# A change to a kernel

A Trainium2 kernel in Tile. Each change is traced through the code before it is run; then its result is given, and at the end why.

## The inputs

The reference program's inputs, by name, type and shape:

~~~text
x: float32 [3125, 256]
src: int32 [53125]
dst: int32 [53125]
edge_attr_3: float32 [53125, 3]
edge_type_8: int32 [53125]
L0_gnn_Wl1: float32 [256, 256]
L0_gnn_Wr1: float32 [256, 256]
L0_gnn_att1: float32 [4, 64]
L0_gnn_b1: float32 [256]
L0_gnn_Wl2: float32 [256, 256]
L0_gnn_Wr2: float32 [256, 256]
L0_gnn_att2: float32 [1, 256]
L0_gnn_b2: float32 [256]
L0_ffn_W_fx: float32 [256, 512]
L0_ffn_b_fx: float32 [512]
L0_ffn_W_x: float32 [256, 512]
L0_ffn_b_x: float32 [512]
L0_ffn_W_slice: float32 [64, 64]
L0_ffn_b_slice: float32 [64]
L0_ffn_W_q: float32 [64, 64]
L0_ffn_W_k: float32 [64, 64]
L0_ffn_W_v: float32 [64, 64]
L0_ffn_W_out: float32 [512, 256]
L0_ffn_b_out: float32 [256]
L0_ffn_temperature: float32 [1, 8, 1, 1]
L1_gnn_weight: float32 [8, 256, 256]
L1_gnn_h_bias: float32 [256]
L1_gnn_loop_weight: float32 [256, 256]
L1_ffn_W_gat: float32 [256, 16]
L1_ffn_att_src: float32 [4, 4]
L1_ffn_att_dst: float32 [4, 4]
L1_ffn_b_gat: float32 [16]
L1_ffn_ln_gamma: float32 [16]
L1_ffn_ln_beta: float32 [16]
L1_ffn_W1: float32 [4, 256, 512]
L1_ffn_b1: float32 [4, 512]
L1_ffn_W2: float32 [4, 512, 256]
L1_ffn_b2: float32 [4, 256]
L1_ffn_edge_index: int32 [2, 65536]
L2_gnn_W1: float32 [256, 256]
L2_gnn_b1: float32 [256]
L2_gnn_W2: float32 [256, 256]
L2_gnn_b2: float32 [256]
L2_ffn_router_w: float32 [32, 256]
L2_ffn_router_b: float32 [32]
L2_ffn_W1: float32 [32, 256, 64]
L2_ffn_b1: float32 [32, 64]
L2_ffn_W2: float32 [32, 64, 256]
L2_ffn_b2: float32 [32, 256]
L3_gnn_W: float32 [256, 256]
L3_gnn_a_src: float32 [8, 32]
L3_gnn_a_dst: float32 [8, 32]
L3_gnn_edge_W: float32 [256, 3]
L3_gnn_edge_b: float32 [256]
L3_gnn_bias: float32 [256]
L3_ffn_Wg: float32 [256, 8]
L3_ffn_bg: float32 [8]
L3_ffn_W1: float32 [8, 256, 1024]
L3_ffn_b1: float32 [8, 1024]
L3_ffn_W2: float32 [8, 1024, 256]
L3_ffn_b2: float32 [8, 256]
~~~

## The kernel

This version passes the check below. Parts that the changes do not touch are left out, as marked.

~~~python
import itertools
import math
from contextlib import ExitStack
from types import SimpleNamespace
import concourse.bass as bass
import concourse.tile as tile
from concourse import mybir
from concourse._compat import with_exitstack
from concourse.masks import make_identity
F32 = mybir.dt.float32
BF16 = mybir.dt.bfloat16
I32 = mybir.dt.int32
AF = mybir.ActivationFunctionType
ALU = mybir.AluOpType
AX = mybir.AxisListType
PSUM = bass.MemoryType.PSUM
DRAM = bass.MemoryType.DRAM
P = 128
D = 256
KD = D // P
N = 3125
NT = (N + P - 1) // P
NP = NT * P
# ... lines 24 to 33 left out
def parts(tc, a, k, X, XNT):
    nc = tc.nc
    dram, ident, ident_b, lane, ones = k.dram, k.ident, k.ident_b, k.lane, k.ones
    def row(ap, n, pool, name):
        t = pool.tile([P, n], F32, name=name)
        nc.sync.dma_start(t, bass.AP(tensor=ap.tensor, offset=ap.offset, ap=[[0, P], [1, n]]))
        return t
# ... lines 41 to 52 left out
    def root_from(s, v, r, least):
        nc.vector.tensor_scalar_max(s, s, least)
        nc.vector.reciprocal(r, s)
        nc.vector.tensor_mul(r, r, v)
        nc.vector.tensor_add(s, s, r)
        nc.vector.tensor_scalar(s, s, 0.5, least, op0=ALU.mult, op1=ALU.max)
        nc.vector.reciprocal(r, s)
# ... lines 60 to 70 left out
        with tc.tile_pool(name="ln", bufs=1) as lp:
            xn = into if into is not None else lp.tile([P, NT, D], F32, name="xn")
# ... lines 73 to 95 left out
        rec = keep.tile([parts, J, words], F32, name=name + "_rec0")
        rec_i = rec.bitcast(I32)
        s_i = sp.tile([parts, J], I32, name="s_i")
        d_i = sp.tile([parts, J], I32, name="d_i")
# ... lines 100 to 106 left out
        nc.vector.tensor_single_scalar(t_i, d_i, 7, op=ALU.logical_shift_right)
        w_f = sp.tile([parts, J], F32, name="w_f")
        nc.vector.tensor_copy(w_f, t_i)
        past = sp.tile([parts, J], F32, name="past")
        nc.vector.tensor_scalar(past, d_i, float(N), None, op0=ALU.is_ge)
        nc.vector.scalar_tensor_tensor(w_f, past, 1000.0, w_f, op0=ALU.mult, op1=ALU.add)
# ... lines 113 to 121 left out
        before = sp.tile([P, P], F32, name="before")
# ... lines 123 to 140 left out
        nc.vector.tensor_scalar(pos, w_f, float(NT), DROPPED, op0=ALU.is_ge, op1=ALU.mult)
# ... lines 142 to 151 left out
        nc.gpsimd.iota(tile_no, pattern=[[1, TW]], base=0, channel_multiplier=0,
                       allow_small_or_imprecise_dtypes=True)
# ... lines 154 to 186 left out
        src, dst = a["L1_ffn_edge_index"][0], a["L1_ffn_edge_index"][1]
# ... lines 188 to 196 left out
        rec, pos_i, win = (keep.tile(list(d.shape), d.dtype, name=f"route_{n}")
                           for n, d in zip(("rec0", "pos", "win"), k.route))
# ... lines 199 to 211 left out
    def gather(pool, table, width, idx, name="g"):
        g = pool.tile([P, width], F32, name=name)
        gather.last = nc.gpsimd.indirect_dma_start(out=g, out_offset=None, in_=table,
                                                  in_offset=bass.IndirectOffsetOnAxis(ap=idx, axis=0))
        return g
    def one_hot(pool, rec, t):
        oh = pool.tile([P, P], F32, name="oh")
# ... lines 219 to 297 left out
    def sum_edges(T, rec, win, table, idx_word, acc, width, count=False):
# ... lines 299 to 315 left out
        oh = pool.tile([P, s.shape[1], E], F32, name=name)
        at = pool.tile([P, s.shape[1]], F32, name=name + "_at")
        nc.vector.tensor_tensor(oh, s, spread(best, [P, s.shape[1], E]), ALU.not_equal)
        nc.vector.scalar_tensor_tensor(oh, oh, 1000.0, iota_e, op0=ALU.mult, op1=ALU.add)
# ... lines 320 to 324 left out
        nc.gpsimd.iota(iota_e, pattern=[[0, NT], [1, E]], base=0, channel_multiplier=0,
                       allow_small_or_imprecise_dtypes=True)
        return iota_e
    def top2_gates(pool, s, E, iota_e=None):
# ... lines 329 to 349 left out
        st = pool.tile([E, NP], F32, name=name)
# ... lines 351 to 395 left out
            wlr = gp.tile([P, KD, 2 * D], F32, name="wlr")
# ... lines 397 to 458 left out
        PR = H // 2
# ... lines 460 to 528 left out
            at = sc.tile([P, PR, C], F32, name="at")
# ... lines 530 to 593 left out
        R = 8
# ... lines 595 to 627 left out
    def gat_gates(gc, O, hg, tmp, rows, iota_e=None):
        H, C = 4, 4
        HC, n = H * C, O.shape[1]
        S = [P, n, HC]
# ... lines 632 to 735 left out
        E, H = 32, 64
        PR = E // 2
# ... lines 738 to 783 left out
    def layer_gat_attr(rec, win, T):
# ... lines 785 to 788 left out
        with tc.tile_pool(name="ac", bufs=1) as ac:
# ... lines 790 to 798 left out
            M = ac.tile([P, NT, H], F32, name="M")
# ... lines 800 to 820 left out
                    att = pool.tile([4, P], F32, name="att")
# ... lines 822 to 843 left out
    def layer_moe():
        E = 8
        with tc.tile_pool(name="fc", bufs=1) as fc:
# ... lines 847 to 849 left out
            with tc.tile_pool(name="fps", bufs=2, space=PSUM) as fps:
# ... lines 851 to 857 left out
def general(tc, a, out, k):
    nc = tc.nc
    with tc.tile_pool(name="gconst", bufs=1) as const:
        X = const.tile([P, NT, D], F32, name="X")
# ... lines 862 to 876 left out
        deg = const.tile([P, NT], F32, name="deg")
        rec, win, T = f.sort_edges("edges", const, a["src"], a["dst"], 125, main_extra)
# ... lines 879 to 892 left out
E = 53125
EP = 125
EJ = E // EP
RW = 6
C4 = 4
def profile():
# ... lines 899 to 903 left out
    for g in range(NT):
        d = 1
        while True:
            tail = max(1.0 - sum(p[:d]), 0.0)
            c = N * tail
# ... lines 909 to 913 left out
KS = profile()
OFF = [sum(KS[:g]) for g in range(NT)]
TOT = sum(KS)
DC = KS[0] + 3
GD = 20
BATCH = 5
RJ = 512
RQ = N // 25
R1W = 568
R1S = R1W + 16
RC = 16
RSUB = 144
R2W = 520
KR = [n - 1 for n in KS]
OFFR = [sum(KR[:g]) for g in range(NT)]
TOTR = sum(KR)
# ... lines 930 to 936 stand in the diff
    return nc.gpsimd.indirect_dma_start(out=out_, out_offset=None, in_=table, in_offset=index(idx))
def scatter(tc, group, table, idx, in_, **bounds):
    s = tc.nc.gpsimd.indirect_dma_start(out=table, out_offset=index(idx), in_=in_, in_offset=None, **bounds)
    tc.declare_no_dep(s.ins, group=group, reason="each node has a row of its own")
    tc.add_to_no_dep_group(group, s.ins)
def pipeline(tc, seq, bufs, lead, fetch, steps, tail, beside=None, pace=2):
    at = SimpleNamespace(fetched=0, step=0, live=0, tails=[])
    n = len(seq)
    def turn():
        for _ in range(2):
# ... lines 947 to 951 left out
        if at.step < at.fetched or at.fetched == n:
            for j, step in enumerate(steps):
# ... lines 954 to 961 left out
        for t in list(at.tails):
            done = next(t, None)
# ... lines 964 to 972 left out
    ET = mybir.EngineType
    with tc.manual_schedule(engines={ET.PE, ET.Activation, ET.DVE}):
        with tc.manual_schedule(engines={ET.Pool, ET.SP}):
# ... lines 976 to 979 left out
def with_scores(nc, pool, w, att_r, H, name):
    C = D // H
    t = pool.tile([P, KD, D], F32, name=name)
    for k in range(KD):
        v = w[:, k, :].rearrange("p (h c) -> p h c", h=H)
        tv = t[:, k, :].rearrange("p (h c) -> p h c", h=H)
        nc.vector.tensor_mul(tv, v[:, :, :C], att_r.rearrange("p (h c) -> p h c", h=H))
        nc.vector.tensor_reduce(v[:, :, C:], tv, AX.X, ALU.add)
        nc.vector.tensor_scalar(v[:, :, C:], v[:, :, C:], 0.6, None, op0=ALU.mult)
def norm_stats(nc, f, pool, xs, name):
    n = len(xs)
    st = pool.tile([P, n, 6], F32, name=name + "_st")
    mv = pool.tile([P, n, 2], F32, name=name + "_mv")
    for i, x in enumerate(xs):
        nc.vector.bn_stats(st[:, i, :], x)
        nc.vector.bn_aggr(mv[:, i, :], st[:, i, :])
    var = pool.tile([P, n], F32, name=name + "_var")
    nc.vector.tensor_scalar_add(var, mv[:, :, 1], 1e-5)
    return mv, f.root(pool, var, [P, n], 1e-12, name)
# ... lines 999 to 1005 left out
def by_degree(tc, k, pool, psum, name, cls, total, slots, record, table, bad, ranks=None, into=None):
    nc = tc.nc
    R, M = cls.shape[0], cls.shape[1]
    cls_f = pool.tile([P, DC], F32, name="cls_f")
    nc.gpsimd.iota(cls_f, pattern=[[1, DC]], base=0, channel_multiplier=0, allow_small_or_imprecise_dtypes=True)
    before = pool.tile([P, P], F32, name="before")
# ... lines 1012 to 1016 left out
    S = [R, DC, M]
    oh = pool.tile(S, F32, name="oh0")
# ... lines 1019 to 1063 left out
        for _ in range(4):
            yield 0
def turned_round(nc, k, pool, psum, rank_i, record, into, first):
    R, M = rank_i.shape[0], rank_i.shape[1]
# ... lines 1068 to 1095 left out
    ps = psum(5 * NT)
# ... lines 1097 to 1109 left out
        at = pool.tile([P, 1], F32, name="tr_p")
        nc.gpsimd.iota(at, pattern=[[0, 1]], base=g * P, channel_multiplier=1, allow_small_or_imprecise_dtypes=True)
        nc.vector.scalar_tensor_tensor(at, at, float(first), at, op0=ALU.is_ge, op1=ALU.mult)
        nc.vector.tensor_tensor(into_i[:, g, 0:1], into_i[:, g, 0:1], at, ALU.add)
    yield 0
def route_keys(tc, a, k, pool, bad):
    nc = tc.nc
    k.keys_d = k.dram.tile([P, RJ + P], I32, name="keys_d")
    k.route_n = k.dram.tile([P, 1], F32, name="route_n")
    key = pool.tile([P, RJ + P], I32, name="rk")
    s_i = pool.tile([P, RJ], I32, name="rk_s")
    d_i = pool.tile([P, RJ], I32, name="rk_d")
    u = pool.tile([P, RJ], I32, name="rk_u")
    for t, i in ((s_i, 0), (d_i, 1)):
        nc.sync.dma_start(t, a["L1_ffn_edge_index"][i].rearrange("(p j) -> p j", j=RJ))
    nc.gpsimd.iota(u, pattern=[[0, RJ // P], [1, P]], base=0, channel_multiplier=0)
    nc.gpsimd.iota(key[:, RJ : RJ + RQ + 1], pattern=[[-25, RQ + 1]], base=3400, channel_multiplier=0)
    nc.vector.memset(key[:, RJ + RQ + 1 :], 0)
    here = pool.tile([P, RJ], F32, name="rk_h")
    nc.vector.tensor_scalar(here, d_i, float(N), None, op0=ALU.is_lt)
    n = pool.tile([P, 1], F32, name="rk_n")
    nc.vector.tensor_reduce(n, here, AX.X, ALU.add)
    nc.sync.dma_start(k.route_n, n)
    nc.vector.tensor_scalar(bad, n, float(R1W - RQ - 1), None, op0=ALU.is_gt)
    nc.vector.tensor_scalar(d_i, d_i, 3200.0, -1.0, op0=ALU.min, op1=ALU.mult)
    nc.vector.tensor_scalar(key[:, :RJ], d_i, 3400.0, None, op0=ALU.add)
    nc.vector.tensor_single_scalar(key, key, 19, op=ALU.logical_shift_left)
    nc.vector.tensor_scalar_min(s_i, s_i, N - 1)
    nc.vector.tensor_single_scalar(s_i, s_i, 7, op=ALU.logical_shift_left)
    nc.vector.tensor_tensor(s_i, s_i, u, ALU.bitwise_or)
    nc.vector.tensor_tensor(key[:, :RJ], key[:, :RJ], s_i, ALU.bitwise_or)
    nc.vector.memset(u, 2 ** 19 - 1)
    nc.vector.tensor_tensor(key[:, RJ : RJ + RQ + 1], key[:, RJ : RJ + RQ + 1], u[:, : RQ + 1], ALU.bitwise_or)
    nc.sync.dma_start(k.keys_d, key)
# ... lines 1144 to 1149 left out
            nc.vector.match_replace(out=keys, in_to_replace=top, in_values=keys, imm_value=-1.0)
            yield 0
def marks(nc, sorted_, marks_, n, at):
    for c in list(range(0, n - 8, 8)) + [n - 8]:
        nc.vector.max_index(out=at[:, c : c + 8], in_max=marks_[:, c : c + 8], in_values=sorted_)
        yield 0
def prologue(tc, a, k):
# ... lines 1157 to 1163 stand in the diff
            tc.tile_pool(name="prp", bufs=1, space=PSUM) as prp, \
            tc.tile_pool(name="prq", bufs=2, space=PSUM) as prq:
        d_i = pr.tile([EP, EJ], I32, name="d_i")
        nc.sync.dma_start(d_i, a["dst"].rearrange("(p j) -> p j", j=EJ))
        nx = pr.tile([EP - 1, 1], I32, name="nx")
# ... lines 1169 to 1251 stand in the diff
        nc.vector.memset(ends[:, EJ - 1 :], 1.0)
        nc.vector.tensor_tensor(ends[:, : EJ - 1], d_i[:, 1:], d_i[:, :-1], ALU.is_gt)
        nc.vector.tensor_tensor(ends[: EP - 1, EJ - 1 :], nx, d_i[: EP - 1, EJ - 1 :], ALU.is_gt)
        nc.vector.tensor_tensor(ends, ends, own, ALU.is_gt)
# ... lines 1256 to 1294 stand in the diff
    q = ctx.enter_context(tc.tile_pool(name="q", bufs=1))
# ... lines 1296 to 1312 stand in the diff
    live = q.tile([P, TOT], F32, name="live")
    slot = q.tile([P, KS[0]], F32, name="slot")
    nc.gpsimd.iota(slot, pattern=[[1, KS[0]]], base=0, channel_multiplier=0,
                   allow_small_or_imprecise_dtypes=True)
    zeros = q.tile([P, W1], F32, name="zeros")
    nc.vector.memset(zeros, 0.0)
    zero = zeros[0:1, :D]
    def pid(g):
        return PRi[:, g, 0:1]
    def table_of(name, width, rows=NP + 1):
        t = dram.tile([rows, width], F32, name=name)
        nc.sync.dma_start(t[NP : NP + 1, :], zero[:, :width])
        return t
    def batches():
        return [range(b, b + BATCH) for b in range(0, NT, BATCH)]
    def to_columns(pool, psum, x, into, plus=0.0):
        ps = psum.tile([P, KD, P], F32, name="tps", bufs=2)
        for c in range(KD):
            nc.tensor.transpose(ps[:, c, :], x[:, c * P : (c + 1) * P], ident)
        nc.scalar.activation(into, ps, AF.Copy, bias=plus)
    def norm_pieces(pool, psum, gs, into=None, then=()):
        n = len(gs)
        st = pool.tile([P, n, 6], F32, name="ln_st")
        mv = pool.tile([P, n, 2], F32, name="ln_mv")
        var, s_, r = (pool.tile([P, n], F32, name="ln_" + k_) for k_ in ("var", "s", "r"))
        for i, g in enumerate(gs):
            nc.vector.bn_stats(st[:, i, :], X[:, g, :])
# ... lines 1340 to 1345 left out
        xns, pss = {}, {}
        def scaled(g):
            i = g - gs[0]
            xns[g] = into[:, g, :] if into is not None else pool.tile([P, D], F32, name="xn")
            nc.vector.tensor_scalar(xns[g], X[:, g, :], mv[:, i, 0:1], r[:, i : i + 1],
                                    op0=ALU.subtract, op1=ALU.mult)
# ... lines 1352 to 1360 left out
        for _ in norm_pieces(pool, psum, gs, into):
# ... lines 1362 to 1373 left out
    def expert_places(pool, psum, ohs, n_exp, rows, T, pos_i, real=None):
        M = NT * len(ohs)
        S = [P, n_exp, M]
        oh = pool.tile(S, F32, name="pl_oh")
# ... lines 1378 to 1385 left out
        before = pool.tile([P, P], F32, name="pl_before")
# ... lines 1387 to 1399 left out
        n_f = pool.tile([P, n_exp], F32, name="pl_nf")
# ... lines 1401 to 1403 left out
        base = pool.tile([P, n_exp], F32, name="pl_base")
# ... lines 1405 to 1417 left out
        TW = -(-T // WG) * WG
        tile_no = pool.tile([1, TW], F32, name="pl_no")
        nc.gpsimd.iota(tile_no, pattern=[[1, TW]], base=0, channel_multiplier=0,
                       allow_small_or_imprecise_dtypes=True)
        past = pool.tile([1, TW, n_exp], F32, name="pl_past")
# ... lines 1423 to 1437 left out
        nc.gpsimd.iota(lane_p, pattern=[[0, 1]], base=0, channel_multiplier=1, allow_small_or_imprecise_dtypes=True)
        ps = psum.tile([P, 3 * n], F32, name="sb_ps", bufs=1)
# ... lines 1440 to 1479 left out
    def weigh(pool, psum, g, L, H, tiles, own=0, exps=None, bias=None):
        K = KS[g]
# ... lines 1482 to 1489 left out
        E = L
        if H == 4:
            E = exps(g, K * H).rearrange("p (k h) -> p k h", h=H)
# ... lines 1493 to 1504 left out
        held = []
# ... lines 1506 to 1511 left out
        todo = list(zip(chunks(g), tiles))
# ... lines 1513 to 1536 left out
    def gat(H, table, own_rows, att, fixed, expo, gp, mp, sp, psum, opened, finish, beside=None, ranked=0,
            bias=None):
        W = D + H
        C = D // H
        st = {}
        att_row = fixed[:, :W]
        nc.vector.memset(att_row, 1.0)
        nc.scalar.copy(att_row.rearrange("p (h c) -> p h c", h=H)[:, :, :C], att.rearrange("p (h c) -> p h c", h=H))
# ... lines 1545 to 1547 left out
        if H == 1:
            exps = expo[:, :P]
            nc.scalar.copy(exps, ident)
        def fetch(g, c, n, last):
            if c == 0:
                for a_ in range(g, min(g + 2, NT)):
                    if a_ not in st:
                        st[a_] = SimpleNamespace(R=own_rows(a_), tiles={})
            t = st[g].tiles[c] = gp.tile([P, C4, W + ranked], F32, name="gt")
            for s in range(n - last):
                gather(nc, t[:, s, :], table, recs_i[:, OFF[g] + c + s, 0:1])
        def own(g, c, n, last):
            if c == 0:
# ... lines 1561 to 1567 stand in the diff
                                 st[g].R[1][:, None, :].to_broadcast([P, n, W]))
            v = m[:, :n, :].rearrange("p s w -> p (s w)").rearrange("p (h c) -> p h c", h=n * H)[:, :, :C]
            nc.scalar.activation(v, v, AF.Abs)
            ms[g, c] = m
        def score(g, c, n, last):
            m, L = ms.pop((g, c)), st[g].L[:, c : c + n, :]
            nc.vector.tensor_mul(m[:, :n, :], m[:, :n, :], att_row[:, None, :].to_broadcast([P, n, W]))
# ... lines 1575 to 1579 left out
            if ranked:
                nc.scalar.copy(recs_i[:, OFF[g] + c : OFF[g] + c + n, 0], st[g].tiles[c][:, :n, W])
        ms = {}
        def tail(g):
            if H == 1:
                yield 0
            yield from weigh(sp, psum, g, st[g].L, H, list(st[g].tiles.values()), 1, exps, bias)
            st.pop(g)
            yield from finish(g, *weighed.pop(g))
        pipeline(tc, all_chunks(), gbufs, 8, fetch, (own, add, score), tail, beside)
    def plain_sum(table, idx, gp, psum, start, tail, beside=None):
        accs, tiles = {}, {}
        def fetch(g, c, n, last):
            t = tiles[g, c] = gp.tile([P, C4, D], F32, name="gt")
# ... lines 1594 to 1606 left out
    TILES, at = [], 0
# ... lines 1608 to 1614 left out
    TB = -(-at // P)
# ... lines 1616 to 1619 left out
    with tc.tile_pool(name="ep", bufs=1) as pool:
        NJ = max(n for _, n, _ in TILES)
        firsts = pool.tile([P, GD, NJ], F32, name="ep_first")
        for g, (w, _, _) in enumerate(TILES):
            nc.gpsimd.iota(firsts[:, g, :], pattern=[[w, NJ]], base=w, channel_multiplier=0,
                           allow_small_or_imprecise_dtypes=True)
        j_f = pool.tile([P, 1], F32, name="ep_j")
        nc.gpsimd.iota(j_f, pattern=[[0, 1]], base=0, channel_multiplier=1, allow_small_or_imprecise_dtypes=True)
        past = pool.tile([P, GD, NJ], F32, name="ep_past")
        nc.vector.tensor_scalar(past, firsts, j_f, None, op0=ALU.is_le)
# ... lines 1630 to 1641 left out
        for g, (w, _, _) in enumerate(TILES):
# ... lines 1643 to 1649 left out
    def edge_columns(wp, pool):
        W = pool.tile([P, TB, 2, P], F32, name="em_w")
        nc.vector.memset(W, 512.0)
        for g, (w, n, at) in enumerate(TILES):
            e = w * KS[g]
            full, rest = P // w, P % w * KS[g]
            rows = slots_of(g).rearrange("(s m) -> s m", s=2)
# ... lines 1657 to 1663 left out
        nc.gpsimd.iota(columns, pattern=[[1, 256]], base=0, channel_multiplier=0,
                       allow_small_or_imprecise_dtypes=True)
# ... lines 1666 to 1674 left out
        w, n, at = TILES[g]
# ... lines 1676 to 1684 left out
        w, n, _ = TILES[g]
# ... lines 1686 to 1719 left out
        at = keys[:, :P].bitcast(mybir.dt.uint32)
# ... lines 1721 to 1723 left out
        n_f = keys[:, 2 * P : 3 * P]
        nc.vector.tensor_sub(n_f[:, :RQ], at_f[:, 1 : RQ + 1], at_f[:, :RQ])
        nc.vector.tensor_scalar_add(n_f[:, :RQ], n_f[:, :RQ], -1.0)
        base = keys[:, 3 * P : 3 * P + 1]
        nc.gpsimd.iota(base, pattern=[[0, 1]], base=1, channel_multiplier=R1S, allow_small_or_imprecise_dtypes=True)
        nc.vector.tensor_scalar(at_f[:, :RQ], at_f[:, :RQ], base, None, op0=ALU.add)
        yield 0
        ps = psum.tile([P, W1], F32, name="lr", bufs=2)[:RQ, : 2 * P]
# ... lines 1732 to 1744 left out
    def route_merge(pool, psum, pieces, G):
        Gi = G.bitcast(I32)
        S = [RQ, P, RC]
        n = pool.tile([RQ, P], F32, name="rm_n")
        nc.vector.tensor_copy(n, pieces[:, 1, :])
        bad = pool.tile([P, 5], F32, name="rm_bad")
# ... lines 1751 to 1767 left out
        ps = psum(2)
        nc.tensor.matmul(ps, ones, count, start=True, stop=True)
# ... lines 1770 to 1774 left out
        nc.gpsimd.iota(local, pattern=[[0, 1]], base=2 - 3400 + 24, channel_multiplier=25,
                       allow_small_or_imprecise_dtypes=True)
        t_i = pool.tile(S, I32, name="rm_t")
        u = pool.tile(S, I32, name="rm_u")
        nc.gpsimd.iota(u, pattern=[[RC, P], [1, RC]], base=0, channel_multiplier=0)
# ... lines 1780 to 1815 left out
        at = pool.tile([RQ, 32], mybir.dt.uint32, name="rm_at")
# ... lines 1817 to 1819 left out
        deg = pool.tile([RQ, 25], F32, name="rm_deg")
        nc.vector.tensor_sub(deg, at_f[:, 1:], at_f[:, :25])
        nc.vector.tensor_scalar_add(deg, deg, -1.0)
        base = pool.tile([P, 1], F32, name="rm_base")
        nc.gpsimd.iota(base, pattern=[[0, 1]], base=1, channel_multiplier=R2W, allow_small_or_imprecise_dtypes=True)
        nc.vector.tensor_scalar(at_f, at_f, base[:RQ, :], None, op0=ALU.add)
        ids = pool.tile([P, 25], F32, name="rm_ids")
        nc.gpsimd.iota(ids, pattern=[[1, 25]], base=0, channel_multiplier=25, allow_small_or_imprecise_dtypes=True)
# ... lines 1828 to 1833 left out
        cls = pool.tile([RQ, 25], F32, name="rm_cls")
        nc.vector.tensor_scalar(cls, deg, 1.0, float(DC - 1), op0=ALU.add, op1=ALU.min)
        nc.vector.tensor_scalar_max(cls, cls, 0.0)
        yield from by_degree(tc, k, pool, psum, "perm2", cls, N, KR, (ids[:RQ, :], at_f[:, :25], deg), None,
                             bad[:, 2:3], None, (PR2, N))
        ps = psum(5)
        nc.tensor.matmul(ps, ones, bad, start=True, stop=True)
# ... lines 1841 to 1845 left out
    T2 = dram.tile([NP, W1], F32, name="T2")
    R2 = dram.tile([NT, P, 2 * W1], F32, name="R2")
    gbufs = 14
    with tc.tile_pool(name="gg", bufs=gbufs) as gp, tc.tile_pool(name="gm", bufs=3) as mp, \
            tc.tile_pool(name="gs", bufs=3) as sp, tc.tile_pool(name="gw", bufs=1) as wp, \
# ... lines 1851 to 1853 left out
        att1 = f.row(a["L0_gnn_att1"], D, wp, "att1")
        att2 = f.row(a["L0_gnn_att2"], D, wp, "att2")
        b1 = f.row(a["L0_gnn_b1"], D, wp, "b1")
        b2 = f.row(a["L0_gnn_b2"], D, wp, "b2")
        wlr = wp.tile([P, 2, KD, W1], F32, name="wlr2")
        for s, n in enumerate(("Wl2", "Wr2")):
            nc.sync.dma_start(wlr[:, s, :, :D], a["L0_gnn_" + n].rearrange("(k p) n -> p k n", p=P))
            with_scores(nc, wp, wlr[:, s], att2, 1, "ws")
        for r in (att1, att2):
# ... lines 1863 to 1875 stand in the diff
        def finish1(g, acc, den):
            e = sp.tile([P, D], F32, name="e", bufs=2)
            nc.scalar.activation(e, acc, AF.Relu, scale=-1.0)
            nc.scalar.activation(e, e, AF.Exp, scale=-1.0)
            yield 0
            h = sp.tile([P, D], F32, name="h")
            nc.vector.scalar_tensor_tensor(h, acc, 0.0, e, op0=ALU.max, op1=ALU.add)
# ... lines 1883 to 1886 left out
            for s in range(2):
                ps = psum.tile([P, W1], F32, name="lr", bufs=2)
                for c in range(KD):
                    nc.tensor.matmul(ps, ht[:, c, :], wlr[:, s, c, :], start=(c == 0), stop=(c == KD - 1))
# ... lines 1891 to 1894 left out
        gat(4, k.T1, own_rows1, att1, fixed, expo, gp, mp, sp, psum, opened1, finish1, ranked=1,
            bias=b1)
        nc.vector.tensor_scalar(live, pen, 1.0 / BIG, 1.0, op0=ALU.mult, op1=ALU.add)
        z = wp.tile([P, KD, D], F32, name="ws").rearrange("p k d -> p (k d)")[:, :TOT]
        nc.vector.scalar_tensor_tensor(z, recs_i[:, :, 0], 8.0, recs_i[:, :, 1], op0=ALU.mult, op1=ALU.add)
        nc.vector.tensor_scalar(z, z, float(-8 * NP), None, op0=ALU.add)
        nc.vector.tensor_mul(z, z, live)
        nc.vector.tensor_scalar(relz, z, float(8 * NP), None, op0=ALU.add)
        def own_rows2(g):
            R = sp.tile([P, 2, W1], F32, name="R", bufs=5)
# ... lines 1905 to 1920 left out
    with tc.tile_pool(name="rt", bufs=1) as rt_pool:
# ... lines 1922 to 1926 left out
        H, C, INNER = 8, 64, 512
        PP = H // 2
        with tc.tile_pool(name="sc", bufs=1) as sc:
# ... lines 1930 to 1950 left out
            with tc.tile_pool(name="tkp", bufs=1, space=PSUM) as tkp, tc.tile_pool(name="sk", bufs=2) as sk:
# ... lines 1952 to 2549 left out
    with tc.tile_pool(name="ag", bufs=abufs) as gp, tc.tile_pool(name="am", bufs=2) as mp, \
# ... lines 2551 to 2672 left out
        def tail(g):
            L = Ls.pop(g)
# ... lines 2675 to 2702 left out
    with tc.tile_pool(name="fc", bufs=1) as fc, tc.tile_pool(name="fw", bufs=2) as fw, \
            tc.tile_pool(name="fx", bufs=2) as fx, tc.tile_pool(name="fps", bufs=2, space=PSUM) as fps:
# ... lines 2705 to 2740 left out
        ld, xt, ht, ys = {}, {}, {}, {}
# ... lines 2742 to 2758 left out
        def turn_rows3(j):
            xt[j] = fx.tile([P, KD, R3], F32, name="xt")
# ... lines 2761 to 2776 left out
        def given_back3(j):
            _, _, _, w2, b2 = ld.pop(j)
# ... lines 2779 to 2799 left out
        for b, gs in enumerate(batches()):
            y = fx.tile([P, 2, BATCH, D], F32, name="y", bufs=2)
            for i, engine in enumerate((nc.sync, nc.scalar)):
                r = i * NP + gs[0] * P
                engine.dma_start(y[:, i, :, :], top_out[r : r + BATCH * P, :].rearrange("(t p) d -> p t d", p=P))
            for g in gs:
# ... lines 2806 to 2808 left out
                scatter(tc, "out", out, pid(g), X[:, g, :], bounds_check=N - 1, oob_is_err=False)
@with_exitstack
def tile_network(ctx: ExitStack, tc: tile.TileContext, a: dict, out: bass.AP):
    nc = tc.nc
    const = ctx.enter_context(tc.tile_pool(name="const", bufs=1))
    k = SimpleNamespace(dram=ctx.enter_context(tc.tile_pool(name="dram", bufs=1, space=DRAM)))
    k.ident = const.tile([P, P], F32, name="ident")
    make_identity(nc, k.ident)
    k.ident_b = const.tile([P, P], BF16, name="ident_b")
    nc.vector.tensor_copy(k.ident_b, k.ident)
    k.lane = const.tile([P, P], F32, name="lane")
    nc.gpsimd.iota(k.lane, pattern=[[1, P]], base=0, channel_multiplier=0,
# ... lines 2821 to 2826 stand in the diff
    v = nc.values_load(k.flag[0:1, 0:1], min_val=0, max_val=1)
    with tc.If(v == 0) as c:
        quick(tc, a, out, k)
    with c.Else():
        pass
_INS = """x src dst edge_attr_3 edge_type_8 L0_gnn_Wl1 L0_gnn_Wr1 L0_gnn_att1 L0_gnn_b1 L0_gnn_Wl2 L0_gnn_Wr2
L0_gnn_att2 L0_gnn_b2 L0_ffn_W_fx L0_ffn_b_fx L0_ffn_W_x L0_ffn_b_x L0_ffn_W_slice L0_ffn_b_slice L0_ffn_W_q
# ... lines 2834 to 2839 left out
_OUT = ((N, D), "float32")
# ... lines 2841 to 2861 left out
~~~

## The check

Each version is built for the chip and then run in the instruction-level simulator with its race detector on. The run must end, and the outputs must be finite and agree with the reference within bounds. A version can fail by a data race, a semaphore race, a deadlock, NaN or inf, wrong values, a read of memory that it has not written, or a refusal by the build. The simulator fills memory that was never written with NaN and refuses most reads of bytes that still belong to an earlier tile. Tile gives a tile its slot at its first write; tiles of one tag take their slots in the order in which the code first writes them, while other ready work may be reordered; a deadlock over slots is found when the kernel is built.

## Change 1, to the kernel above

~~~diff
--- before.py
+++ after.py
@@ -930,7 +930,7 @@
 W4 = D + 4
 W1 = D + 1
 W5 = W4 + 1
-RR = W5 + W4 + D
+RR = W4 + W4 + D
 def index(ap):
     return bass.IndirectOffsetOnAxis(ap=ap, axis=0)
 def gather(nc, out_, table, idx):
@@ -1157,7 +1157,6 @@
     nc, dram, ident, ones = tc.nc, k.dram, k.ident, k.ones
     f = parts(tc, a, k, None, None)
     k.rec_d = dram.tile([E + 48, RW], F32, name="rec_d")
-    k.perm_d = dram.tile([NP, 4], F32, name="perm_d")
     k.T1 = dram.tile([NP, W5], F32, name="T1")
     k.R1 = dram.tile([NP, RR], F32, name="R1")
     with tc.tile_pool(name="pr", bufs=1) as pr, tc.tile_pool(name="prw", bufs=3) as prw, \
@@ -1169,83 +1168,184 @@
         nc.sync.dma_start(nx, a["dst"].rearrange("(p j) -> p j", j=EJ)[1:, 0:1])
         X = pr.tile([P, NT, D], F32, name="X0")
         nc.vector.memset(X[:, NT - 1, :], 0.0)
-        nc.scalar.dma_start(X[:, : NT - 1, :], a["x"][: (NT - 1) * P, :].rearrange("(t p) d -> p t d", p=P))
+        for b in range(0, NT, BATCH):
+            e = min(b + BATCH, NT - 1)
+            nc.scalar.dma_start(X[:, b:e, :], a["x"][b * P : e * P, :].rearrange("(t p) d -> p t d", p=P))
         nc.scalar.dma_start(X[:LAST, NT - 1, :], a["x"][(NT - 1) * P :, :])
-        n_f = pr.tile([P, NT], F32, name="n_f")
-        nc.gpsimd.iota(n_f, pattern=[[P, NT]], base=0, channel_multiplier=1,
-                       allow_small_or_imprecise_dtypes=True)
-        first = pr.tile([EP, 1], F32, name="first")
-        nc.vector.tensor_copy(first, d_i[:, 0:1])
-        diag = pr.tile([EP, EP], F32, name="diag")
-        nc.vector.tensor_scalar(diag, ident[:EP, :EP], first, None, op0=ALU.mult)
-        fps = prp.tile([P, P], F32, name="s_ps", bufs=2)[:, :EP]
-        nc.tensor.matmul(fps, ones[:EP, :], diag, start=True, stop=True)
-        lt = pr.tile([P, NT, EP], F32, name="lt")
-        nc.vector.tensor_tensor(lt, fps[:, None, :].to_broadcast([P, NT, EP]),
-                                n_f[:, :, None].to_broadcast([P, NT, EP]), ALU.is_lt)
-        r_f = pr.tile([P, NT], F32, name="r_f")
-        nc.vector.tensor_reduce(r_f, lt, AX.X, ALU.add)
-        nc.vector.tensor_scalar(r_f, r_f, -1.0, 0.0, op0=ALU.add, op1=ALU.max)
-        r_i = pr.tile([P, NT], I32, name="r_i")
-        nc.vector.tensor_copy(r_i, r_f)
-        S = pr.tile([P, NT + 1], F32, name="S")
-        nc.vector.memset(S[:, NT:], float(E))
-        for b in range(0, NT, BATCH):
-            less = prw.tile([P, BATCH, EJ], F32, name="less", bufs=2)
-            for i in range(BATCH):
-                t = b + i
-                rows = prw.tile([P, EJ], I32, name="rows", bufs=6)
-                gather(nc, rows, a["dst"].rearrange("(p j) -> p j", j=EJ), r_i[:, t : t + 1])
-                nc.vector.tensor_scalar(less[:, i, :], rows, n_f[:, t : t + 1], None, op0=ALU.is_lt)
-            nc.vector.tensor_reduce(S[:, b : b + BATCH], less, AX.X, ALU.add)
-        nc.vector.scalar_tensor_tensor(S[:, :NT], r_f, float(EJ), S[:, :NT], op0=ALU.mult, op1=ALU.add)
-        up = pr.tile([P, P], F32, name="up")
-        nc.vector.memset(up, 0.0)
-        nc.vector.tensor_copy(up[:, : P - 1], ident[:, 1:])
-        wrap = pr.tile([P, P], F32, name="wrap")
-        nc.vector.memset(wrap, 0.0)
-        nc.vector.tensor_copy(wrap[:, P - 1 :], ident[:, 0:1])
-        nps = prp.tile([P, P], F32, name="s_ps", bufs=2)[:, :NT]
-        nc.tensor.matmul(nps, up, S[:, :NT], start=True, stop=False)
-        nc.tensor.matmul(nps, wrap, S[:, 1:], start=False, stop=True)
-        real = pr.tile([P, NT], F32, name="real")
-        nc.vector.tensor_scalar(real, n_f, float(N), None, op0=ALU.is_lt)
-        deg = pr.tile([P, NT], F32, name="deg0")
-        nc.vector.tensor_sub(deg, nps, S[:, :NT])
-        nc.vector.tensor_mul(deg, deg, real)
-        past = pr.tile([P, NT], F32, name="past")
-        nc.vector.scalar_tensor_tensor(past, deg, 48.0, S[:, :NT], op0=ALU.add, op1=ALU.add)
-        cls = pr.tile([P, NT], F32, name="cls")
-        nc.vector.tensor_scalar(cls, deg, 1.0, float(DC - 1), op0=ALU.add, op1=ALU.min)
-        nc.vector.tensor_mul(cls, cls, real)
-        bad = pr.tile([P, 6], F32, name="bad")
-        nc.vector.memset(bad, 0.0)
-        ranks = pr.tile([P, NT], F32, name="ranks")
-        for _ in by_degree(tc, k, pr, lambda n: prp.tile([P, P], F32, name="s_ps", bufs=2)[:, :n], "perm", cls,
-                           NP, KS, (n_f, past, deg), k.perm_d, bad[:, 0:1], ranks):
-            pass
-        fall = pr.tile([EP, EJ - 1], F32, name="fall")
-        nc.vector.tensor_tensor(fall, d_i[:, 1:], d_i[:, :-1], ALU.is_lt)
-        nc.vector.tensor_reduce(bad[:EP, 1:2], fall, AX.X, ALU.add)
-        nc.vector.tensor_tensor(bad[: EP - 1, 2:3], nx, d_i[: EP - 1, EJ - 1 :], ALU.is_lt)
-        route_keys(tc, a, k, pr, bad[:, 3:4])
-        rec = pr.tile([EP, EJ, RW], F32, name="rec0")
-        rec_i = rec.bitcast(I32)
+        att = f.row(a["L0_gnn_att1"], D, pr, "att1")
+        wlr = pr.tile([P, 2, KD, W4], F32, name="wlr1")
+        for s, n in enumerate(("Wl1", "Wr1")):
+            for c in range(KD):
+                nc.sync.dma_start(wlr[:, s, c, :].rearrange("p (h c) -> p h c", h=4)[:, :, : D // 4],
+                                  a["L0_gnn_" + n][c * P : (c + 1) * P, :].rearrange("p (h c) -> p h c", h=4))
         s_i = pr.tile([EP, EJ], I32, name="s_i")
         nc.sync.dma_start(s_i, a["src"].rearrange("(p j) -> p j", j=EJ))
         ty = pr.tile([EP, EJ], I32, name="ty")
         nc.sync.dma_start(ty, a["edge_type_8"].rearrange("(p j) -> p j", j=EJ))
         at = pr.tile([EP, EJ, 3], F32, name="attr")
         nc.sync.dma_start(at, a["edge_attr_3"].rearrange("(p j) w -> p j w", j=EJ))
+        nn = pr.tile([EP, NP], F32, name="nn")
+        nc.gpsimd.iota(nn, pattern=[[1, NP]], base=0, channel_multiplier=0, allow_small_or_imprecise_dtypes=True)
+        n_f = pr.tile([P, NT], F32, name="n_f")
+        nc.gpsimd.iota(n_f, pattern=[[P, NT]], base=0, channel_multiplier=1,
+                       allow_small_or_imprecise_dtypes=True)
+        most = pr.tile([P, NT], F32, name="most")
+        for g in range(NT):
+            nc.gpsimd.memset(most[:, g : g + 1], float(E + 48 - KS[g]))
+        many = pr.tile([P, NT], F32, name="many")
+        for g in range(NT):
+            nc.gpsimd.memset(many[:, g : g + 1], float(KS[g]))
+        start = pr.tile([EP, 1], F32, name="start")
+        nc.gpsimd.iota(start, pattern=[[0, 1]], base=0, channel_multiplier=EJ, allow_small_or_imprecise_dtypes=True)
         zero = pr.tile([1, 48 * RW], F32, name="zero")
         nc.gpsimd.memset(zero, 0.0)
         nc.sync.dma_start(k.rec_d[:48, :].rearrange("(o r) w -> o (r w)", o=1), zero)
-        nc.vector.tensor_scalar_min(s_i, s_i, N - 1)
+        rec = pr.tile([EP, EJ, RW], F32, name="rec0")
+        rec_i = rec.bitcast(I32)
+        nc.gpsimd.tensor_scalar_min(s_i, s_i, N - 1)
         nc.gpsimd.tensor_copy(rec_i[:, :, 0], s_i)
         nc.gpsimd.tensor_copy(rec_i[:, :, 1], ty)
-        nc.scalar.copy(rec[:, :, 2:5], at)
+        nc.gpsimd.tensor_copy(rec[:, :, 2:5], at)
         nc.gpsimd.memset(rec[:, :, 5:], 1.0)
         nc.sync.dma_start(k.rec_d[48:, :].rearrange("(p j) w -> p j w", j=EJ), rec)
+        d_f = pr.tile([EP, EJ], F32, name="d_f")
+        first = pr.tile([EP, 1], F32, name="first")
+        follow = pr.tile([EP, 1], F32, name="follow")
+        real = pr.tile([P, NT], F32, name="real")
+        less = pr.tile([P, NT, EJ], BF16, name="less")
+        S = pr.tile([P, NT + 1], F32, name="S")
+        oh = pr.tile([EP, NP], F32, name="rows_oh")
+        base = prp.tile([P, NT], F32, name="base")
+        mv = pr.tile([P, NT, 2], F32, name="ln0_mv")
+        r = pr.tile([P, NT], F32, name="ln0_r")
+        rows, xns = {}, {}
+        def chosen(b):
+            c = slice(b * BATCH * P, (b + 1) * BATCH * P)
+            nc.vector.tensor_scalar(oh[:, c], nn[:, c], follow, None, op0=ALU.is_le)
+            nc.vector.scalar_tensor_tensor(oh[:, c], nn[:, c], first, oh[:, c], op0=ALU.is_gt, op1=ALU.mult)
+        def row(t):
+            rows[t] = prq.tile([P, EJ], F32, name="rows")
+            nc.tensor.matmul(rows[t], oh[:, t * P : (t + 1) * P], d_f, start=True, stop=True)
+            nc.tensor.matmul(base[:, t : t + 1], oh[:, t * P : (t + 1) * P], start, start=True, stop=True)
+        def smaller(t):
+            nc.vector.tensor_scalar(less[:, t, :], rows.pop(t), n_f[:, t : t + 1], None, op0=ALU.is_lt)
+        def counted(b):
+            b = slice(b * BATCH, (b + 1) * BATCH)
+            nc.vector.tensor_reduce(S[:, b], less[:, b, :], AX.X, ALU.add)
+        def stats(b):
+            st = prw.tile([P, BATCH, 6], F32, name="ln0_st")
+            var, s_ = (prw.tile([P, BATCH], F32, name="ln0_" + n) for n in ("var", "s"))
+            g = slice(b * BATCH, (b + 1) * BATCH)
+            for i in range(BATCH):
+                nc.vector.bn_stats(st[:, i, :], X[:, b * BATCH + i, :])
+            for i in range(BATCH):
+                nc.vector.bn_aggr(mv[:, b * BATCH + i, :], st[:, i, :])
+            nc.vector.tensor_scalar_add(var, mv[:, g, 1], 1e-5)
+            nc.scalar.activation(s_, var, AF.Sqrt)
+            return s_, var, r[:, g]
+        def scaled(t):
+            xns[t] = prw.tile([P, D], F32, name="xn0", bufs=6)
+            nc.vector.tensor_scalar(xns[t], X[:, t, :], mv[:, t, 0:1], r[:, t : t + 1],
+                                    op0=ALU.subtract, op1=ALU.mult)
+        def both_rows(t):
+            x = xns.pop(t)
+            ps = prq.tile([P, KD, P], F32, name="tp0")
+            for c in range(KD):
+                nc.tensor.transpose(ps[:, c, :], x[:, c * P : (c + 1) * P], ident)
+            xt = prw.tile([P, KD, P], F32, name="xt0")
+            nc.scalar.copy(xt, ps)
+            rr = prw.tile([P, 2, W4], F32, name="rr0")
+            for s in range(2):
+                ps = prp.tile([P, W4], F32, name="lr0", bufs=2)
+                for c in range(KD):
+                    nc.tensor.matmul(ps, xt[:, c, :], wlr[:, s, c, :], start=(c == 0), stop=(c == KD - 1))
+                nc.scalar.copy(rr[:, s, :], ps)
+            nc.sync.dma_start(k.R1[t * P : (t + 1) * P, : 2 * W4], rr.rearrange("p s w -> p (s w)"))
+            nc.sync.dma_start(k.T1[t * P : (t + 1) * P, :W4], rr[:, 0, :])
+        ET = mybir.EngineType
+        with tc.manual_schedule(engines={ET.PE, ET.Activation, ET.DVE}):
+            nc.vector.tensor_copy(d_f, d_i)
+            nc.vector.tensor_copy(first, d_i[:, 0:1])
+            nc.vector.memset(first[0:1, :], -1.0)
+            nc.vector.memset(follow, 1e6)
+            nc.vector.tensor_copy(follow[: EP - 1, :], nx)
+            chosen(0)
+            for t in range(2):
+                row(t)
+            for b in range(NT // BATCH):
+                if b < NT // BATCH - 1:
+                    chosen(b + 1)
+                ln = stats(b)
+                if b == 0:
+                    nc.vector.tensor_scalar(real, n_f, float(N), None, op0=ALU.is_lt)
+                    for s in range(2):
+                        with_scores(nc, pr, wlr[:, s], att, 4, f"ws{s}")
+                for i in range(BATCH):
+                    t = b * BATCH + i
+                    smaller(t)
+                    if i == 1:
+                        f.root_from(*ln, 1e-12)
+                    if i > 1:
+                        scaled(t - 2)
+                    if t + 2 < NT:
+                        row(t + 2)
+                    if t >= 4:
+                        both_rows(t - 4)
+                counted(b)
+                for i in range(BATCH - 2, BATCH):
+                    scaled(b * BATCH + i)
+            todo = iter(range(NT - 4, NT))
+        up = pr.tile([P, P], F32, name="up")
+        nc.gpsimd.memset(up, 0.0)
+        nc.gpsimd.tensor_copy(up[:, : P - 1], ident[:, 1:])
+        wrap = pr.tile([P, P], F32, name="wrap")
+        nc.gpsimd.memset(wrap, 0.0)
+        nc.gpsimd.tensor_copy(wrap[:, P - 1 :], ident[:, 0:1])
+        bad = pr.tile([P, 6], F32, name="bad")
+        nc.gpsimd.memset(bad, 0.0)
+        ranks = pr.tile([P, NT], F32, name="ranks")
+        deg = pr.tile([P, NT], F32, name="deg0")
+        past = pr.tile([P, NT], F32, name="past")
+        cls = pr.tile([P, NT], F32, name="cls")
+        s_ps = lambda n: prp.tile([P, P], F32, name="s_ps")[:, :n]
+        with tc.manual_schedule(engines={ET.PE, ET.Activation, ET.DVE}):
+            nc.vector.memset(S[:, NT:], float(E))
+            nc.vector.tensor_add(S[:, :NT], S[:, :NT], base)
+            nps = s_ps(NT)
+            nc.tensor.matmul(nps, up, S[:, :NT], start=True, stop=False)
+            nc.tensor.matmul(nps, wrap, S[:, 1:], start=False, stop=True)
+            nc.vector.tensor_sub(deg, nps, S[:, :NT])
+            nc.vector.tensor_mul(deg, deg, real)
+            nc.vector.scalar_tensor_tensor(past, deg, 48.0, S[:, :NT], op0=ALU.add, op1=ALU.add)
+            nc.vector.tensor_scalar(cls, deg, 1.0, float(DC - 1), op0=ALU.add, op1=ALU.min)
+            nc.vector.tensor_mul(cls, cls, real)
+            ranking = by_degree(tc, k, pr, s_ps, "perm", cls, NP, KS, (n_f, past, deg), None, bad[:, 0:1], ranks,
+                                (k.PR, NP))
+            for i, _ in enumerate(ranking):
+                if i % 2:
+                    t = next(todo, None)
+                    if t is not None:
+                        both_rows(t)
+            PRi = k.PR.bitcast(I32)
+            ends_at = pr.tile([P, NT], F32, name="ends_at")
+            nc.vector.tensor_copy(ends_at, PRi[:, :, 1])
+            nc.vector.tensor_sub(ends_at, ends_at, many)
+            nc.vector.tensor_scalar_max(ends_at, ends_at, 0.0)
+            nc.vector.tensor_tensor(k.begins, ends_at, most, ALU.min)
+            nc.vector.tensor_sub(k.blank, many, k.PR[:, :, 2])
+            for t in todo:
+                both_rows(t)
+        for g in range(NT):
+            gather(nc, k.recs[:, OFF[g] : OFF[g] + KS[g], :].rearrange("p k w -> p (k w)"), k.rec_d,
+                   k.begins[:, g : g + 1])
+        nc.scalar.dma_start(k.T1.rearrange("(t p) w -> p t w", p=P)[:, :, W4], ranks)
+        for b in range(0, NT, BATCH):
+            nc.scalar.dma_start(k.R1[b * P : (b + BATCH) * P, 2 * W4 :].rearrange("(t p) d -> p t d", p=P),
+                                X[:, b : b + BATCH, :])
+        fall = pr.tile([EP, EJ - 1], F32, name="fall")
+        nc.vector.tensor_tensor(fall, d_i[:, 1:], d_i[:, :-1], ALU.is_lt)
+        nc.vector.tensor_reduce(bad[:EP, 1:2], fall, AX.X, ALU.add)
+        nc.vector.tensor_tensor(bad[: EP - 1, 2:3], nx, d_i[: EP - 1, EJ - 1 :], ALU.is_lt)
         own = pr.tile([EP, EJ], F32, name="own")
         nc.vector.tensor_tensor(own, s_i, d_i, ALU.is_equal)
         ends = pr.tile([EP, EJ], F32, name="ends")
@@ -1256,39 +1356,13 @@
         nc.vector.tensor_reduce(bad[:EP, 4:5], ends, AX.X, ALU.add)
         nc.vector.scalar_tensor_tensor(real, deg, 0.5, real, op0=ALU.is_lt, op1=ALU.mult)
         nc.vector.tensor_reduce(bad[:, 5:6], real, AX.X, ALU.add)
-        bps = prp.tile([P, P], F32, name="s_ps", bufs=2)[:, :6]
+        route_keys(tc, a, k, pr, bad[:, 3:4])
+        bps = s_ps(6)
         nc.tensor.matmul(bps, ones, bad, start=True, stop=True)
         bsum = pr.tile([P, 1], F32, name="bsum")
         nc.vector.tensor_reduce(bsum, bps, AX.X, ALU.add)
         nc.vector.tensor_scalar_min(bsum, bsum, 1.0)
         nc.vector.tensor_copy(k.flag, bsum[0:1, :])
-        att = f.row(a["L0_gnn_att1"], D, pr, "att1")
-        wlr = pr.tile([P, 2, KD, W4], F32, name="wlr1")
-        for s, n in enumerate(("Wl1", "Wr1")):
-            for c in range(KD):
-                nc.sync.dma_start(wlr[:, s, c, :].rearrange("p (h c) -> p h c", h=4)[:, :, : D // 4],
-                                  a["L0_gnn_" + n][c * P : (c + 1) * P, :].rearrange("p (h c) -> p h c", h=4))
-            with_scores(nc, pr, wlr[:, s], att, 4, f"ws{s}")
-        mv, r = norm_stats(nc, f, pr, [X[:, t, :] for t in range(NT)], "ln0")
-        for t in range(NT):
-            xn = prw.tile([P, D], F32, name="xn0")
-            nc.vector.tensor_scalar(xn, X[:, t, :], mv[:, t, 0:1], r[:, t : t + 1],
-                                    op0=ALU.subtract, op1=ALU.mult)
-            ps = prq.tile([P, KD, P], F32, name="tp0")
-            for c in range(KD):
-                nc.tensor.transpose(ps[:, c, :], xn[:, c * P : (c + 1) * P], ident)
-            xt = prw.tile([P, KD, P], F32, name="xt0")
-            nc.scalar.copy(xt, ps)
-            rr = prw.tile([P, RR], F32, name="rr0")
-            for s in range(2):
-                ps = prq.tile([P, W4], F32, name="lr0")
-                for c in range(KD):
-                    nc.tensor.matmul(ps, xt[:, c, :], wlr[:, s, c, :], start=(c == 0), stop=(c == KD - 1))
-                nc.scalar.copy(rr[:, s * W5 : s * W5 + W4], ps)
-            nc.gpsimd.tensor_copy(rr[:, W4:W5], ranks[:, t : t + 1])
-            nc.gpsimd.tensor_copy(rr[:, W5 + W4 :], X[:, t, :])
-            nc.sync.dma_start(k.R1[t * P : (t + 1) * P, :], rr)
-            nc.sync.dma_start(k.T1[t * P : (t + 1) * P, :], rr[:, :W5])
 @with_exitstack
 def quick(ctx: ExitStack, tc: tile.TileContext, a: dict, out: bass.AP, k):
     nc, dram, ident, ident_b, ones = tc.nc, k.dram, k.ident, k.ident_b, k.ones
@@ -1296,17 +1370,10 @@
     X = q.tile([P, NT, D], F32, name="X")
     XNT = q.tile([P, KD, NP], F32, name="XNT")
     f = parts(tc, a, k, X, XNT)
-    PR = q.tile([P, NT, 4], F32, name="PR")
-    nc.sync.dma_start(PR, k.perm_d.rearrange("(t p) w -> p t w", p=P))
+    PR, blank, recs = k.PR, k.blank, k.recs
     PRi = PR.bitcast(I32)
-    many = q.tile([P, NT], F32, name="many")
-    for g in range(NT):
-        nc.gpsimd.memset(many[:, g : g + 1], float(KS[g]))
-    begins = q.tile([P, NT], I32, name="begins")
-    nc.vector.tensor_tensor(begins, PRi[:, :, 1], many, ALU.subtract)
-    blank = q.tile([P, NT], F32, name="blank")
-    nc.vector.tensor_sub(blank, many, PR[:, :, 2])
-    recs = q.tile([P, TOT, RW], F32, name="recs")
+    own_rank = q.tile([P, NT], F32, name="own_rank")
+    nc.gpsimd.iota(own_rank, pattern=[[P, NT]], base=0, channel_multiplier=1, allow_small_or_imprecise_dtypes=True)
     recs_i = recs.bitcast(I32)
     pen = q.tile([P, TOT], F32, name="pen")
     relz = q.tile([P, TOT], I32, name="relz")
@@ -1561,7 +1628,9 @@
                 opened(g)
                 st[g].L = sp.tile([P, KS[g], H], F32, name="L", bufs=4)
             if last:
-                nc.scalar.copy(st[g].tiles[c][:, n - 1, :], st[g].R[0])
+                nc.scalar.copy(st[g].tiles[c][:, n - 1, :W], st[g].R[0])
+                if ranked:
+                    nc.scalar.copy(st[g].tiles[c][:, n - 1, W:], own_rank[:, g : g + 1])
         def add(g, c, n, last):
             m = st[g].m = mp.tile([P, C4, W], F32, name="m")
             nc.vector.tensor_add(m[:, :n, :], st[g].tiles[c][:, :n, :W],
@@ -1863,13 +1932,12 @@
             nc.vector.tensor_scalar(r, r, 0.4, None, op0=ALU.mult)
         def own_rows1(g):
             o, K = OFF[g], KS[g]
-            gather(nc, recs[:, o : o + K, :].rearrange("p k w -> p (k w)"), k.rec_d, begins[:, g : g + 1])
             R = sp.tile([P, RR], F32, name="R", bufs=5)
             gather(nc, R, k.R1, pid(g))
             nc.vector.tensor_scalar(pen[:, o : o + K], slot[:, :K], blank[:, g : g + 1], -BIG,
                                     op0=ALU.is_lt, op1=ALU.mult)
-            xs[g] = R[:, W5 + W4 :]
-            return R[:, :W5], R[:, W5 : W5 + W4]
+            xs[g] = R[:, 2 * W4 :]
+            return R[:, :W4], R[:, W4 : 2 * W4]
         xs = {}
         def opened1(g):
             nc.scalar.copy(X[:, g, :], xs.pop(g))
@@ -2821,6 +2889,10 @@
                    allow_small_or_imprecise_dtypes=True)
     k.ones = const.tile([P, P], F32, name="ones")
     nc.vector.memset(k.ones, 1.0)
+    k.PR = const.tile([P, NT, 4], F32, name="PR")
+    k.blank = const.tile([P, NT], F32, name="blank")
+    k.begins = const.tile([P, NT], I32, name="begins")
+    k.recs = const.tile([P, TOT, RW], F32, name="recs")
     k.flag = const.tile([1, 1], I32, name="flag")
     k.flag2 = const.tile([1, 1], I32, name="flag2")
     prologue(tc, a, k)
~~~

### Trace

1. Hunks in order.
- `RR = W4 + W4 + D`: 260+260+256 = 776, one less than before.
- `perm_d` goes.
- X is loaded in five batches.
- The old search (`diag`, `lt`, `r_i`, row gathers from DRAM) becomes one-hot matmuls: `nn`, `oh`, `first`, `follow`, `less` (BF16), PSUM tiles `rows`, `base`.
- Layer norm and the T1/R1 rows are interleaved in a manual schedule; `lr0` moves to `prp`, and `s_ps` drops from two slots to one.
- `by_degree` writes into `k.PR`; `k.begins`, `k.blank` and `k.recs` are made in the prologue; the T1 rank column and R1 X columns are separate DMAs.
- `route_keys` moves later.
- `quick` takes PR, blank and recs from `k`, and gets `own_rank`.
- `own` copies `:W` and the rank separately; `own_rows1` loses its record gather.
- `const` gains four tiles.

2. X batches: b = 0, 5, 10, 15 give `e` = b+5; b = 20 gives `min(25, 24)` = 24. Tile 24 has the memset, then the 53-row load (3125-3072). All 25 tiles are written before `bn_stats`. Closed.

3. PSUM banks. `prp`: `base` 1, `lr0` 2, `s_ps` 1. `prq`: `rows` 2, `tp0` 2. That is 4+4 = 8, exactly the core's eight. Widths: rows 425*4 = 1700 B, lr0 1040 B, tp0 1024 B, s_ps 512 B; each is within 2 KiB. `turned_round` asks `psum(5 * NT)` = 125 columns, within 128. Space closes.

4. Does the one-hot choose one row? `oh` = (n <= follow[p]) * (n > first[p]). `first[0:1]` is -1, `follow[124]` stays 1e6, and the others are the next row's first. For ascending dst the intervals (first[p], first[p+1]] are disjoint and cover 0..3199. n = 0 falls in row 0, since -1 < 0 and follow >= 0; a later row with first 0 fails `is_gt`. n = 3199 falls in row 124. An equal first and follow gives an empty interval, which is right.
`start` is 425*p, so `base` is the count in earlier rows and `less` adds those in the chosen row. S(n) = edges with dst < n, as before. Values up to 52700 pass a fp32 matmul; the passing code already sent S values up to 53125 through `up`.

5. `base[:, t : t + 1]` is written by 25 matmuls with `start=True` in one bank. Does each clear the others? The Trainium skill's PSUM page says `first_mm` clears bits, not data, and each column is a single-matmul group. No accumulation is lost. The only reader is `nc.vector.tensor_add(S[:, :NT], S[:, :NT], base)`, with one PSUM input, after the last write to base. Closed.

6. `rows` with two slots. row(0) and row(1) precede the loop; then smaller(t) frees one before row(t+2). At t = 0, smaller(0), row(2). At t = 12, smaller(12), row(14). At t = 23 and 24 no row is issued. Columns: batch b reaches t+2 = 5b+6, in batch b+1; `chosen(b + 1)` was issued first on VectorE, and for b = 4 nothing further is needed. No cycle.

7. `xn0` with six slots. Batch 0: scaled(0) at i = 2, scaled(1) at i = 3, scaled(2) then both_rows(0) at i = 4, then scaled(3), scaled(4). Live: 1..4. Batch 2 (t = 10..14): both_rows(6), both_rows(7), scaled(10) and both_rows(8), scaled(11) and both_rows(9), scaled(12) and both_rows(10), then scaled(13), scaled(14). Never more than four live, and each x exists when popped. `f.root_from(*ln, 1e-12)` at i = 1 fills r before the first scaled at i = 2; arguments (s, var, r) match the definition `root_from(s, v, r, least)`. Last four tiles: `todo` = 21..24; after batch 4 both_rows reached 20. All 25 are covered by the ranking loop and the final loop.

8. Could TensorE, ScalarE and VectorE orders deadlock in the region? TensorE's row(t+2) waits on smaller(t), issued earlier on VectorE. both_rows waits on scaled(t-4), earlier; `tp0` and `lr0` are freed by ScalarE copies in the same order; `rr0` by SP DMAs. with_scores waits only for weight DMAs, and precedes both_rows(0). Every wait points backward.

9. One-slot `s_ps`: `nps` is last read by `tensor_sub(deg, nps, ...)` before ranking starts, so it is released. Inside `by_degree` and `turned_round` most psum lines are left out, so whether two of their tiles overlap is not visible; the printed lines show no overlap. `bps` comes after both.

10. `by_degree(..., None, bad[:, 0:1], ranks, (k.PR, NP))` against the signature: record, table, bad, ranks, into. Positions match. In `turned_round`, with `first` = NP, column 0 is unchanged. Column 1 read as int, column 2 as float, matching the former reads in `quick`. The writing body is left out.

11. `k.begins`: past - K, where past = S+deg+48 lies in 48..53173. Clamps 0 and E+48-K leave genuine values unchanged: the bound is met since past <= E+48. For unsorted data the clamps keep reads in bounds. A fp32-to-int output holds exact integers. The gather reads K*RW words from `rec_d`, whose 48 zero rows and 53125 rows are both written by earlier DMAs to a Tile-tracked buffer.

12. T1 and R1 coverage. T1 columns 0..259 from `rr[:, 0, :]`, column 260 from `ranks`: view (t p), node t*128+p, the layout of `n_f`. R1 columns 0..519 from rr, 520..775 from X. All bytes are written before `quick` gathers. The rank DMA has 4-byte runs: 3200 descriptors over 16 engines, about 200 each, below 65,535. Slow, legal.

13. Own slot: `own` writes `[:, n - 1, :W]` from R[0]; for gat 1, R[0] = R[:, :260] and W = 260. The rank column `W:` is [P,1], from `own_rank` = 128g+p, which is the rank of the node in slot (p, g). The former table rank was the same number. `ranked=0` leaves width W, so no byte is missed. R[1] = 260..519, xs = 520..775, matching R1.

14. Engine legality: GpSimd operands (`s_i`, `rec`, `up`, `wrap`, `most`) are all SBUF. The reduce of BF16 0/1 writes F32 S. The [125,...] tensors start at partition 0, so two-input VectorE operations share a quadrant.

15. Space: new large items per partition are nn 12800, oh 12800, less 21250, against lt 12500 removed; recs exists during the prologue too. `by_degree` sizes need KS, left out, so the total cannot be formed. `quick` swaps equal tiles, and RR shrinks.

16. `real`, `deg`, `bad` are consumed after the ranking; `route_keys` fills bad column 3 before the `bps` matmul. `s_i` is clamped before `own`, as before. Closed.

17. Nothing traced fails. The riskiest new access is the single `s_ps` slot across the left-out ranking code; the printed neighbours close it through `tensor_sub(deg, nps, ...)`. The search itself closes through `follow`/`first`. The forecast is a pass, with the remaining doubt on slot or name sharing in unseen ranking lines.

Verdict before the run: it passes the check (chance of passing: 72 in 100).

### Result

The version passed the check.

## Why change 1 passed

A near version deadlocked:

~~~text
DeadlockException: Deadlock detected!
Tile rows_297 (needed by I-298, InstMatmult from kernel.py::1228) is waiting for a slot of tag 'rows' (without tag= or offset=, a tile's tag is its name) of pool 'prq' (bufs=2); all of that tag's slots are held by rows_265, rows_271.
Tile xn0_275 (needed by I-276, InstTensorScalarPtr from kernel.py::1248) is waiting for a slot of tag 'xn0' (without tag= or offset=, a tile's tag is its name) of pool 'prw' (bufs=3); all of that tag's slots are held by xn0_257, xn0_263, xn0_269.
If the tiles on a line above must be live at the same time, raise bufs= for their tag or give some of them another tag.
  line 2930, in kernel: with tile.TileContext(nc) as tc:
~~~

From that version to this one:

~~~diff
--- before.py
+++ after.py
@@ -1245,5 +1245,5 @@
             return s_, var, r[:, g]
         def scaled(t):
-            xns[t] = prw.tile([P, D], F32, name="xn0")
+            xns[t] = prw.tile([P, D], F32, name="xn0", bufs=6)
             nc.vector.tensor_scalar(xns[t], X[:, t, :], mv[:, t, 0:1], r[:, t : t + 1],
                                     op0=ALU.subtract, op1=ALU.mult)
@@ -1290,10 +1290,10 @@
                     if t + 2 < NT:
                         row(t + 2)
-                    if t >= BATCH + 3:
-                        both_rows(t - BATCH - 3)
+                    if t >= 4:
+                        both_rows(t - 4)
                 counted(b)
                 for i in range(BATCH - 2, BATCH):
                     scaled(b * BATCH + i)
-            todo = iter(range(NT - BATCH - 3, NT))
+            todo = iter(range(NT - 4, NT))
         up = pr.tile([P, P], F32, name="up")
         nc.gpsimd.memset(up, 0.0)
~~~

The easiest place to break was the ring of `xn0` tiles between VectorE's `scaled` and TensorE's `both_rows`, both in code order under `tc.manual_schedule`.

Here `both_rows(t - 4)` trails so that at most four `xn0` tiles await transposing: after batch 0, tiles 1 to 4; later batches never exceed four. `bufs=6` covers that.

The near version had `bufs=3` and `both_rows(t - BATCH - 3)`, a lag of eight. `scaled(0)`, `scaled(1)` and `scaled(2)` filled the ring. The tile order in the message fits `xn0_275` being `scaled(3)`. That blocked VectorE before `smaller(5)`. `rows_265` and `rows_271` fit `row(5)` and `row(6)`, so `row(7)`, `rows_297`, waited for `smaller(5)`. `both_rows(0)`, which frees an `xn0` slot, stood behind it on TensorE, at t = 8.

Both edits matter by count (not run): lag four with three slots sticks at `scaled(4)`, because `both_rows(1)` follows `row(7)`; lag eight with six sticks at `scaled(8)`, because `both_rows(2)` follows `row(12)`, which needs `smaller(10)`.

The rule comes from the message: a tile waits until a slot of its tag is free.

On a chip. No chip run of this version is shown, and a pass in the simulator leaves that open.

The trace in hindsight. The forecast was right. Step 7 decided it: its peak of four live `xn0` tiles recounts correctly, and step 8's backward waits hold with that ring. Step 17 named "the single `s_ps` slot" as the riskiest access; the near run broke at `xn0` and `rows` instead. Step 15's tally is incomplete: besides `lt`, the diff also removes the old `less` (two slots of 8500 bytes) and the SBUF `rows` (six slots of 1700 bytes). 

Steps 9, 10 and 15 rested partly on left-out lines: the PSUM requests inside `by_degree`, the body of `turned_round`, and the space total. The pass settles that, in the check, the one-slot `s_ps` did not block, the PR table was right for the tested input, and SBUF space sufficed.

To carry over. When a manual schedule makes one engine trail another, count the tiles live at the widest point, including the extra ones issued at a batch's end, against `bufs`. Then check whether the release stands behind another ring's wait on the blocked engine.
